# A change to a kernel

A Trainium2 kernel in raw Bass. Each change is traced through the code before it is run; then its result is given, and at the end why.

## The inputs

From the reference program:

~~~python
kernel_name = 'mk_hybrid_d1_jaxref_r4_1fb269'
~~~

The reference program's inputs, by name, type and shape:

~~~text
L0_attn_a_x: float32 [2, 2048, 256]
L0_attn_a_WQ: float32 [256, 256]
L0_attn_a_bQ: float32 [256]
L0_attn_a_WK: float32 [256, 256]
L0_attn_a_bK: float32 [256]
L0_attn_a_WV: float32 [256, 256]
L0_attn_a_bV: float32 [256]
L0_attn_a_WO: float32 [256, 256]
L0_attn_a_bO: float32 [256]
L0_attn_a_WQr: float32 [16, 16]
L0_attn_a_WKr: float32 [16, 16]
L0_attn_b_A_log: float32 [256, 16]
L0_attn_b_D_param: float32 [256]
L0_attn_b_W_bc: float32 [256, 32]
L0_attn_b_W_dt: float32 [256, 64]
L0_attn_b_W_dtproj: float32 [64, 256]
L0_attn_b_b_dtproj: float32 [256]
L0_ffn_router_w: float32 [64, 256]
L0_ffn_w_gate: float32 [64, 256, 192]
L0_ffn_w_up: float32 [64, 256, 192]
L0_ffn_w_down: float32 [64, 192, 256]
L0_ffn_ws_gate_up: float32 [256, 384]
L0_ffn_ws_down: float32 [192, 256]
~~~

## The kernel

This version passes the check below. Parts that the changes do not touch are left out, as marked.

~~~python
from contextlib import ExitStack
import numpy as np
import concourse.bass as bass
from concourse import mybir
F32 = mybir.dt.float32
BF16 = mybir.dt.bfloat16
I32 = mybir.dt.int32
U32 = mybir.dt.uint32
ALU = mybir.AluOpType
ACT = mybir.ActivationFunctionType
AX = mybir.AxisListType
P = 128
BATCH, SEQ, D = 2, 2048, 256
TOK = BATCH * SEQ
TILES = TOK // P
DC = D // P
HEADS, DK = 16, 16
GT = 4
GROUP = GT * P
GROUPS = TOK // GROUP
KT = SEQ // P
QC = SEQ // GROUP
LN_EPS = 1e-5
BANK = 512
EXPERTS, TOP, CAP, FF = 64, 8, 128, 192
FC, FP = 2, 96
ROW = D + EXPERTS
# ... lines 28 to 39 left out
    def sb(self, name, shape, dt=F32):
        return self.ctx.enter_context(self.nc.sbuf_tensor(f"{self.tag}_{name}", shape, dt))
    def ps(self, name, shape, dt=F32):
        return self.ctx.enter_context(self.nc.psum_tensor(f"{self.tag}_{name}", shape, dt))
    def sem(self, name):
        self.sems.append(self.nc.alloc_semaphore(f"{self.tag}_{name}"))
        return self.sems[-1]
# ... lines 47 to 51 left out
    def __init__(self, eng, sem, start=0):
        self.eng, self.sem, self.start, self.n = eng, sem, start, 0
# ... lines 54 to 59 left out
    def __init__(self, eng, turn, a=1, b=0, held=None):
        self.eng, self.turn, self.a, self.b = eng, turn, a, b
# ... lines 62 to 73 left out
def v(x):
    return x.value() if isinstance(x, Step) else x
def early(n, k):
    return isinstance(n, int) and n < k
def turns(eng, body, count, ring, first, last):
    assert (last - first) % ring == 0 and first >= 1
    for n in range(first):
        body(n, n % ring, n // ring, count - 1 - n)
    with eng.Fori(0, (last - first) // ring) as i:
        at = Step(eng, i)
        for n in range(first, first + ring):
            body(at * ring + n, n % ring, at + n // ring, count - last)
    for n in range(last, count):
        body(n, n % ring, n // ring, count - 1 - n)
# ... lines 88 to 111 left out
def phase_qkv(nc, io, x_sb, v_sb, ident, q_dram, k_dram, sums, table):
    with ExitStack() as ctx:
# ... lines 114 to 134 left out
        w_in = m.sem("w_in")
        x_in = m.sem("x_in")
        consts = m.sem("consts")
        cleared = m.sem("cleared")
        blocks = m.sem("blocks")
# ... lines 140 to 147 left out
        turned = m.sem("turned")
# ... lines 149 to 162 left out
        FIRST, LAST = 2, GROUPS - 2
# ... lines 164 to 238 left out
        def _(dve):
# ... lines 240 to 252 left out
            def norm(n):
                own = Chain(dve, dve_own, n * OWN_LN)
                rows = [tile_of(x_sb, v(n * GT) + j) for j in range(GT)]
# ... lines 256 to 341 left out
def phase_attention(nc, v_sb, a_sb, q_dram, k_dram):
    SLOTS = 3
    NH = BATCH * HEADS
    STEPS = QC * KT
    HALF = 8
    GR = STEPS // HALF
    LEAD = KT
    LOADS = 2 * len(Q_PARTS)
    FIRST, LAST = 1, NH - 4
    assert (LAST - FIRST) % SLOTS == 0 and STEPS % SLOTS == 1
    with ExitStack() as ctx:
# ... lines 353 to 369 left out
        O = pO[:, 0:KT * (DK + 1)].rearrange("p (t c d) -> p t c d", c=QC, d=DK + 1)
# ... lines 371 to 373 left out
        consts = m.sem("consts")
# ... lines 375 to 380 left out
        summed = m.sem("summed")
# ... lines 382 to 391 left out
        def heads(eng, head, first=FIRST, last=LAST):
            for n in range(first):
                head(n, n % SLOTS, n // SLOTS, NH - 1 - n)
            with eng.Fori(0, (last - first) // SLOTS) as i:
                at = Step(eng, i)
# ... lines 397 to 451 left out
        def _(act):
# ... lines 453 to 457 left out
            def head(n, s, turn, ahead):
                for g in range(GR):
                    if not (start(n) and g < 2):
                        act.wait_ge(summed, v(GR * n + g - 1))
# ... lines 462 to 471 left out
        def _(dve):
# ... lines 473 to 478 left out
            def negate(n, s):
# ... lines 480 to 483 left out
                dve.tensor_scalar(nm[:, 0, :], mx[:, :], -1.0, None, ALU.mult).then_inc(nm_hi, 1)
                dve.wait_ge(nm_hi, v(n + 1))
                dve.scalar_tensor_tensor(out=nm[:, 1, :], in0=mx[:, :], scalar=-1.0, in1=nm[:, 0, :],
                                         op0=ALU.mult, op1=ALU.subtract).then_inc(nm_ready, 1)
# ... lines 488 to 492 left out
            def normalise(n):
# ... lines 494 to 498 left out
                dve.tensor_tensor(dst.rearrange("p n (c t) d -> p (n c) t d", c=QC),
                                  O[:, :, :, 0:DK].rearrange("p t c d -> p c t d"),
                                  rden[:, :, :].rearrange("p c (t a) -> p c t a", a=1).to_broadcast([P, QC, GT, DK]),
                                  ALU.mult).then_inc(normed, 1)
# ... lines 503 to 525 left out
        def _(pe):
# ... lines 527 to 544 left out
            def values(n, s, g, half):
                if half == 0:
                    pe.wait_ge(expd, v(STEPS * n + HALF * (g + 1)))
# ... lines 548 to 551 left out
                for j in range(QC * half, QC * half + QC):
                    t, c = (HALF * g + j) // QC, j % QC
                    mm = pe.matmul(pA[32 * c:32 * c + DK + 1, :], vh[s][:, t, :],
                                   probs[:, (HALF * g + j) % (2 * HALF), :],
                                   start=(t == 0), stop=(t == KT - 1), skip_group_check=True)
                if half:
                    mm.then_inc(summed, 1)
            def combine(n, last=False):
# ... lines 560 to 564 left out
                for t in range(GT):
                    mm = pe.matmul(O[:, t, :, :].rearrange("p c d -> p (c d)"), acc_sb[:, t * P:(t + 1) * P],
                                   comb[:, :, :].rearrange("p c d -> p (c d)"), start=True, stop=True)
                mm.then_inc(combined, 1)
# ... lines 569 to 603 left out
def phase_attention_out(nc, io, x_sb, a_sb, ident):
    with ExitStack() as ctx:
# ... lines 606 to 608 left out
        rows = m.sb("rows", [P, 2, GT, D])
# ... lines 610 to 612 left out
        w_in = m.sem("w_in")
        staged = m.sem("staged")
        turned = m.sem("turned")
# ... lines 616 to 621 left out
        def _(sp):
            sp.dma_start(wo[:, :, :], io["WO"].rearrange("(c p) n -> p c n", p=P)).then_inc(w_in, 16)
            sp.dma_start(bo[:, :], row_bcast(io["bO"], D)).then_inc(w_in, 16)
        @block.gpsimd
        def _(pool):
            pool.wait_ge(w_in, 32)
            with pool.Fori(0, GROUPS) as g:
                rows_g = x_sb[:, bass.ds(g * GT, GT), :]
                pool.tensor_tensor(rows_g, rows_g,
                                   bo[:, :].rearrange("p (a n) -> p a n", a=1).to_broadcast([P, GT, D]),
                                   ALU.add).then_inc(biased, 1)
        @block.scalar
        def _(act):
            def stage(n, s):
                if not early(n, 2):
                    act.wait_ge(turned, v(n - 1))
                src = a_sb[:, bass.ds(v(n) // QC, 1), :, bass.ds((v(n) % QC) * GT, GT), :]
                act.activation(rows[:, s, :, :].rearrange("p t (h d) -> p h t d", d=DK),
                               src.rearrange("p b h t d -> p (b h) t d"), ACT.Copy).then_inc(staged, 1)
            def group(n, s, turn, ahead):
                act.wait_ge(turned, v(n + 1))
                if not early(n, 2):
                    act.wait_ge(made, v(n * 2 - 2))
                act.activation(aT[:, s, :, :], pT[:, :, :], ACT.Copy).then_inc(aT_ready, 1)
# ... lines 646 to 662 left out
        def _(pe):
            pe.wait_ge(w_in, 32)
            def turn_group(n, s):
# ... lines 666 to 668 left out
                for c in range(DC):
                    for t in range(GT):
                        mm = pe.transpose(pT[:, c, t * P:(t + 1) * P], rows[:, s, t, c * P:(c + 1) * P], ident[:, :])
                mm.then_inc(turned, 1)
            def group(n, s, turn, ahead):
# ... lines 674 to 676 left out
                for j in range(2):
                    if not early(n, 1):
                        pe.wait_ge(added, v(n * 2 + (j - 1)))
                    for t in range(2):
                        for c in range(DC):
                            at = (2 * j + t) * P
                            mm = pe.matmul(pO[:, j, t * D:(t + 1) * D], aT[:, s, c, at:at + P], wo[:, c, :],
                                           start=(c == 0), stop=(c == DC - 1))
                    mm.then_inc(made, 1)
            turn_group(0, 0)
            turns(pe, group, GROUPS, 2, 2, GROUPS - 2)
def phase_route(nc, io, tag, x_sb, ident, table, order, xnT_all):
    G = 4
    N = TILES // G
    HT = TILES // 2
    with ExitStack() as ctx:
        m = Mem(nc, ctx, tag)
        rw = m.sb("rw", [EXPERTS, D])
        rwT = m.sb("rwT", [P, DC, EXPERTS])
        ranki = m.sb("ranki", [P, TILES], I32)
# ... lines 697 to 701 left out
        rows = m.sb("rows", [P, 2, G, ROW])
        xnT = m.sb("xnT", [P, DC, GROUP])
        lg = m.sb("lg", [P, G, EXPERTS])
        less = m.sb("less", [P, G, EXPERTS])
        mx = m.sb("mx", [P, G])
        left = m.sb("left", [P, G, EXPERTS])
        top = m.sb("top", [P, G, TOP])
        mask = m.sb("mask", [P, G, EXPERTS])
        ex = m.sb("ex", [P, G, EXPERTS])
        exm = m.sb("exm", [P, G, EXPERTS])
        den = m.sb("den", [P, G])
        rden = m.sb("rden", [P, G])
        val = m.sb("val", [P, 2, 2, EXPERTS])
# ... lines 715 to 717 left out
        VT = pV[:, 0:2 * P]
        w_in = m.sem("w_in")
        consts = m.sem("consts")
# ... lines 721 to 727 left out
        turned = m.sem("turned")
# ... lines 729 to 740 left out
        FIRST, LAST = 2, N - 2
        @block.sync
        def _(sp):
            sp.dma_start(rw[:, :], io["router_w"]).then_inc(w_in, 16)
            dst = table[0:TOK, :].rearrange("(h t p) c -> p h t c", p=P, h=2)
            def group(n, s, turn, ahead):
                sp.wait_ge(weights, v(n + 1))
                for h in range(2):
                    sp.dma_start(dst[:, h, bass.ds(v(n * 2), 2), :], rows[:, s, 2 * h:2 * h + 2, :])\
                      .then_inc(stored[s], 16)
            turns(sp, group, N, 2, FIRST, LAST)
# ... lines 752 to 754 left out
        def _(pool):
# ... lines 756 to 760 left out
            turns(pool, group, N, 2, FIRST, LAST)
        @block.scalar
        def _(act):
            def copy_xnT(n):
                act.wait_ge(turned, v(n + 1))
                if not early(n, 1):
                    act.wait_ge(logits, v(n))
                act.activation(xnT[:, :, :], pT[:, :, :], ACT.Copy).then_inc(xnT_ready, 1)
                act.activation(xnT_all[:, :, bass.ds(v(n * GROUP), GROUP)], pT[:, :, :], ACT.Copy).then_inc(kept, 1)
# ... lines 770 to 777 left out
            turns(act, group, N, 2, FIRST, LAST)
            act.wait_ge(kept, N)
        @block.vector
        def _(dve):
# ... lines 782 to 784 left out
            dve.tensor_copy(rwT[:, :, :], pT[:, :, 0:EXPERTS]).then_inc(rwT_ready, 1)
# ... lines 786 to 790 left out
            def norm(n, s, turn):
# ... lines 792 to 794 left out
                for q in range(G):
                    dve.tensor_scalar(rows[:, s, q, 0:D], tile_of(x_sb, v(n * 2) + HT * (q // 2) + q % 2),
                                      mom[:, 4, q:q + 1], rstd[:, q:q + 1],
                                      ALU.subtract, ALU.mult).then_inc(xn_ready, 1)
# ... lines 799 to 801 left out
            def group(n, s, turn, ahead):
# ... lines 803 to 810 left out
                dve.tensor_copy(lg[:, :, :].rearrange("p g e -> p (g e)"), pL[:, s, 0:G * EXPERTS]).then_inc(lg_out, 1)
# ... lines 812 to 818 left out
                dve.tensor_tensor(less[:, :, :], lg[:, :, :],
                                  mx[:, :].rearrange("p (g a) -> p g a", a=1).to_broadcast([P, G, EXPERTS]),
# ... lines 821 to 828 left out
                rk = rank[:, :].rearrange("p (h t) -> p h t", h=2)[:, :, bass.ds(v(n * 2), 2)]
                dve.tensor_tensor(val[:, :, :, :].rearrange("p t h e -> p h t e"),
                                  mask[:, :, :].rearrange("p (h t) e -> p h t e", h=2),
                                  rk.rearrange("p h (t a) -> p h t a", a=1).to_broadcast([P, 2, 2, EXPERTS]),
                                  ALU.mult).then_inc(val_ready, 1)
                dve.wait_ge(exp_ready, v(n + 1))
                dve.wait_ge(val_ready, v(n + 1))
                own(dve.tensor_tensor(exm[:, :, :], ex[:, :, :], mask[:, :, :], ALU.mult))
                own.settle()
                own(dve.tensor_reduce(den[:, :], exm[:, :, :], AX.X, ALU.add))
# ... lines 839 to 842 left out
                dve.tensor_tensor(rows[:, s, :, D:ROW], exm[:, :, :],
                                  rden[:, :].rearrange("p (g a) -> p g a", a=1).to_broadcast([P, G, EXPERTS]),
                                  ALU.mult).then_inc(weights, 1)
            def keep_order(n):
                dve.wait_ge(val_turned, v(n + 1))
                dve.tensor_copy(order[:, bass.ds(v(n * 256), 256)], VT).then_inc(val_out, 1)
            moments(0)
            norm(0, 0, 0)
            turns(dve, group, N, 2, FIRST, LAST)
# ... lines 852 to 855 left out
        def _(pe):
            pe.wait_ge(w_in, 16)
            for c in range(DC):
                mm = pe.transpose(pT[:, c, 0:EXPERTS], rw[:, c * P:(c + 1) * P], ident[0:EXPERTS, 0:EXPERTS])
            mm.then_inc(rw_turned, 1)
            pe.wait_ge(rwT_ready, 1)
            def turn_group(n, s):
# ... lines 863 to 865 left out
                for c in range(DC):
                    for q in range(G):
                        mm = pe.transpose(pT[:, c, q * P:(q + 1) * P], rows[:, s, q, c * P:(c + 1) * P], ident[:, :])
                mm.then_inc(turned, 1)
            def logits_of(n, s):
# ... lines 871 to 873 left out
                for q in range(G):
                    for c in range(DC):
                        mm = pe.matmul(pL[:, s, q * EXPERTS:(q + 1) * EXPERTS], xnT[:, c, q * P:(q + 1) * P],
                                       rwT[:, c, :], start=(c == 0), stop=(c == DC - 1))
                mm.then_inc(logits, 1)
            def group(n, s, turn, ahead):
                if ahead:
                    turn_group(n + 1, (s + 1) % 2)
                    logits_of(n + 1, (s + 1) % 2)
                pe.wait_ge(val_ready, v(n + 1))
                if not early(n, 1):
                    pe.wait_ge(val_out, v(n))
                for j in range(2):
                    mm = pe.transpose(VT[:, j * P:(j + 1) * P], val[:, j, :, :].rearrange("p h e -> p (h e)"),
                                      ident[:, :])
                mm.then_inc(val_turned, 1)
            turn_group(0, 0)
            logits_of(0, 0)
# ... lines 892 to 899 stand in the diff
    with ExitStack() as ctx:
        m = Mem(nc, ctx, tag)
        firsts = m.sb("firsts", [P, CAP])
        both = m.sb("both", [EXPERTS, 2 * CAP])
        slots = m.sb("slots", [EXPERTS, CAP])
        sloti = m.sb("sloti", [P, 1], I32)
        slotf = m.sb("slotf", [P, 1])
        found = m.sb("found", [P, EXPERTS])
        empty = m.sb("empty", [P, EXPERTS])
        ids = m.sb("ids", [P, EXPERTS], I32)
        s_wgu = m.sb("s_wgu", [P, DC, 2 * FF])
        s_wd = m.sb("s_wd", [FP, FC, D])
# ... lines 912 to 927 stand in the diff
        pY = m.ps("pY", [P, 2, BANK])
        pI = m.ps("pI", [P, BANK])
        s_bank = [pX[0:FP, 0, :], pX[0:FP, 1, :], pG[0:FP, 0, :], pG[0:FP, 1, :]]
        ids_own = m.sem("ids_own")
        moved = m.sem("moved")
        listed = m.sem("listed")
        ids_turned = m.sem("ids_turned")
        ids_ready = m.sem("ids_ready")
        s_w_in = m.sem("s_w_in")
        s_gated = m.sem("s_gated")
        s_out = m.sem("s_out")
        s_hh_ready = m.sem("s_hh_ready")
# ... lines 940 to 949 stand in the diff
        gated = m.sem("gated")
        silu_ready = m.sem("silu_ready")
        hh_ready = m.sem("hh_ready")
        down = m.sem("down")
# ... lines 954 to 982 stand in the diff
                    rows = x_sb[:, bass.ds(v(n * 2) + HT * h, 2), :]
                    pool.tensor_tensor(rows, rows, s_y[:, h, :].rearrange("p (t d) -> p t d", t=2), ALU.add)\
                        .then_inc(s_added, 1)
            def shared(n, s, turn, ahead):
                for c in range(FC):
                    pool.wait_ge(s_out, v(n * 4 + (c + 3)))
                    if not early(n, 2):
                        pool.wait_ge(s_down, v(n * 2 - 2))
                    pool.tensor_tensor(s_hh[:, s, c, :], s_gu[:, s, c, :], s_gu[:, s, FC + c, :], ALU.mult)\
                        .then_inc(s_hh_ready, 1)
                if not early(n, 1):
                    shared_add(n - 1)
# ... lines 995 to 1027 stand in the diff
        @block.scalar
        def _(act):
            def shared_y(n, h):
                act.wait_ge(s_down, v(n * 2 + (h + 1)))
                if not early(n, 1):
                    act.wait_ge(s_added, v(n * 2 + (h - 1)))
                act.activation(s_y[:, h, :], pY[:, h, :], ACT.Copy).then_inc(s_y_ready, 1)
            def shared(n, s, turn, ahead):
                for f in range(2 * FC):
                    act.wait_ge(s_gated, v(n * 4 + (f + 1)))
                    if not early(n, 2):
                        act.wait_ge(s_hh_ready, v(n * 2 - 2))
                    act.activation(s_gu[:, s, f, :], s_bank[f], ACT.Silu if f < FC else ACT.Copy).then_inc(s_out, 1)
                    if f % 2 and not early(n, 1):
                        shared_y(n - 1, f // 2)
# ... lines 1043 to 1062 stand in the diff
            def largest(out, src):
                for k in range(CAP // TOP):
                    own(dve.max(out[:, k * TOP:(k + 1) * TOP], src))
                    own.settle()
                    if k < CAP // TOP - 1:
                        own(dve.match_replace(src, out[:, k * TOP:(k + 1) * TOP], src, 0.0))
                        own.settle()
            largest(firsts, order[:, :])
            dve.tensor_copy(both[:, 0:CAP], firsts[0:EXPERTS, :]).then_inc(listed, 1)
# ... lines 1072 to 1078 stand in the diff
            own(dve.tensor_scalar(found[:, :], pI[:, 0:EXPERTS], -1.0, float(TOK), ALU.mult, ALU.add))
# ... lines 1080 to 1101 stand in the diff
            def shared_down(n, s, h):
                pe.wait_ge(s_hh_ready, v(n * 2 + 2))
                if not early(n, 1):
                    pe.wait_ge(s_y_ready, v(n * 2 + (h - 1)))
                for q in range(2):
                    for c in range(FC):
                        at = (2 * h + q) * P
                        mm = pe.matmul(pY[:, h, q * D:(q + 1) * D], s_hh[:, s, c, at:at + P], s_wd[:, c, :],
                                       start=(c == 0), stop=(c == FC - 1))
                mm.then_inc(s_down, 1)
            def shared(n, s, turn, ahead):
                for f in range(2 * FC):
                    if not early(n, 1):
                        pe.wait_ge(s_out, v(n * 4 + (f - 3)))
                    for c in range(DC):
                        mm = pe.matmul(s_bank[f], s_wgu[:, c, f * FP:(f + 1) * FP],
                                       xnT_all[:, c, bass.ds(v(n * GROUP), GROUP)],
                                       start=(c == 0), stop=(c == DC - 1))
                    mm.then_inc(s_gated, 1)
                    if f % 2 and not early(n, 1):
                        shared_down(n - 1, (s + 1) % 2, f // 2)
            turns(pe, shared, N, 2, 2, N - 2)
            for h in range(2):
                shared_down(N - 1, (N - 1) % 2, h)
            pe.wait_ge(listed, 2)
# ... lines 1127 to 1168 stand in the diff
        part = m.sb("part", [P, 2, 2, GT, D])
        s_in = [m.sem(f"s_in{s}") for s in range(2)]
        added = m.sem("added")
        stored = m.sem("stored")
        block = ctx.enter_context(nc.Block())
        FIRST, LAST = 2, GROUPS - 2
        def group_of(a, n):
            return a[:, bass.ds(v(n * GT), GT), :]
        @block.sync
        def _(sp):
            def load(n, s):
                if not early(n, 2):
                    sp.wait_ge(added, v((n - 1) * 2))
                for q in range(2):
                    src = sums[q][0:TOK, :].rearrange("(t p) d -> p t d", p=P)
# ... lines 1184 to 1191 left out
            turns(sp, group, GROUPS, 2, FIRST, LAST)
            sp.wait_ge(stored, 16 * GROUPS)
        @block.vector
        def _(dve):
            def group(n, s, turn, ahead):
                dve.wait_ge(s_in[s], v(turn * 32 + 32))
                for q in range(2):
# ... lines 1199 to 1201 left out
                    dve.tensor_tensor(row, row, part[:, s, q, :, :], ALU.add).then_inc(added, 1)
            turns(dve, group, GROUPS, 2, FIRST, LAST)
            dve.wait_ge(added, 2 * GROUPS)
def ffn(nc, io, tag, x_sb, ident, table, sums, out):
    with ExitStack() as ctx:
# ... lines 1207 to 1209 left out
        phase_route(nc, io, tag + "r", x_sb, ident, table, order, xnT_all)
        phase_experts(nc, io, tag + "e", x_sb, ident, order, xnT_all, table, sums)
        if out is not None:
            phase_merge(nc, tag + "m", x_sb, sums, out)
STATES, DT_RANK = 16, 64
BC = 2 * STATES
def phase_ssm_in(nc, io, tag, x_sb, sums, ident, xnT, delta, du, bc3, negA, dcol, sel, bc_dram):
    with ExitStack() as ctx:
# ... lines 1218 to 1245 left out
        w_in = m.sem("w_in")
# ... lines 1247 to 1249 left out
        consts = m.sem("consts")
# ... lines 1251 to 1254 left out
        turned = m.sem("turned")
# ... lines 1256 to 1273 left out
        FIRST, LAST = 2, GROUPS - 2
        def cols(a, n):
            at = bass.ds(v(n * GROUP), GROUP)
            return a[:, :, at] if len(a.shape) == 3 else a[:, at]
        @block.sync
        def _(sp):
            def load(n, s):
                if not early(n, 2):
                    sp.wait_ge(merged, v(n * 2 - 2))
                for q in range(2):
                    src = sums[q][0:TOK, :].rearrange("(t p) d -> p t d", p=P)
                    sp.dma_start(part[:, s, q, :, :], src[:, bass.ds(v(n * GT), GT), :]).then_inc(s_in[s], 16)
            load(0, 0)
            sp.dma_start(wdt[:, :, :], io["W_dt"].rearrange("(c p) r -> p c r", p=P)).then_inc(w_in, 16)
            sp.dma_start(wdp[:, :], io["W_dtproj"]).then_inc(w_in, 16)
            with nc.allow_non_contiguous_dma(reason="short rows of small weights"):
                for r in range(3):
                    sp.dma_start(wbc[:, :, BC * r:BC * r + BC],
                                 io["W_bc"].rearrange("(c p) n -> p c n", p=P)).then_inc(w_in, 16)
                sp.dma_start(bcol[:, :], io["b_dtproj"].rearrange("(c p) -> p c", p=P)).then_inc(w_in, 16)
                sp.dma_start(dcol[:, :], io["D_param"].rearrange("(c p) -> p c", p=P)).then_inc(w_in, 16)
                sp.dma_start(alog[:, :, :], io["A_log"].rearrange("(c p) n -> p c n", p=P)).then_inc(w_in, 16)
            def group(n, s, turn, ahead):
# ... lines 1297 to 1299 left out
                sp.dma_start(bc_dram[:, bass.ds(v(n * GROUP), GROUP)], bc_row[:, s, :]).then_inc(row_stored[s], 16)
            turns(sp, group, GROUPS, 2, FIRST, LAST)
# ... lines 1302 to 1304 left out
        def _(pool):
# ... lines 1306 to 1312 left out
            def merge(n, s, turn):
                pool.wait_ge(s_in[s], v(turn * 32 + 32))
                rows = x_sb[:, bass.ds(v(n * GT), GT), :]
                for q in range(2):
                    if q:
                        pool.wait_ge(merged, v(n * 2 + 1))
                    pool.tensor_tensor(rows, rows, part[:, s, q, :, :], ALU.add).then_inc(merged, 1)
            def product(n):
                pool.wait_ge(delta_ready, v(n + 1))
                pool.wait_ge(xnT_ready, v(n * 2 + 2))
                pool.tensor_tensor(cols(du, n), cols(delta, n), cols(xnT, n), ALU.mult).then_inc(du_ready, 1)
# ... lines 1324 to 1332 left out
            turns(pool, group, GROUPS, 2, FIRST, LAST)
# ... lines 1334 to 1337 left out
        def _(act):
            act.wait_ge(w_in, 16 * 8)
            act.activation(alog[:, :, :], alog[:, :, :], ACT.Exp).then_inc(a_ready, 1)
            def copy_xnT(n):
                act.wait_ge(turned, v(n + 1))
                act.activation(cols(xnT, n), pT[:, :, :], ACT.Copy).then_inc(xnT_ready, 2)
            def group(n, s, turn, ahead):
# ... lines 1345 to 1347 left out
                act.activation(low[:, :], pL[0:DT_RANK, :], ACT.Copy).then_inc(low_ready, 1)
# ... lines 1349 to 1351 left out
                act.activation(bc_hi[:, :], pB[0:3 * BC, :], ACT.Copy).then_inc(hi_ready, 1)
                if not early(n, 2):
                    act.wait_ge(row_stored[s], v(turn * 16))
                act.activation(bc_row[:, s, :], pB[0:BC, :], ACT.Copy).then_inc(row_ready, 1)
                act.wait_ge(hi_ready, v(n + 1))
                act.activation(cols(bc3, n)[0:BC, :], bc_hi[0:BC, :], ACT.Copy).then_inc(hi_placed, 1)
# ... lines 1358 to 1376 left out
        def _(dve):
            dve.wait_ge(a_ready, 1)
            dve.tensor_scalar(negA[:, :, :], alog[:, :, :], -1.0, None, ALU.mult).then_inc(a_ready, 1)
            dve.wait_ge(consts, 1)
            OWN_LN, OWN_BC, OWN_SOFT = 10, 2, 3
            def norm(n):
# ... lines 1383 to 1387 left out
                if not early(n, 1):
                    dve.wait_ge(turned, v(n))
                for j in range(GT):
                    dve.tensor_scalar(xn[:, j, :], tile_of(x_sb, v(n * GT) + j), mom[:, 4, j:j + 1], rstd[:, j:j + 1],
                                      ALU.subtract, ALU.mult).then_inc(xn_ready, 1)
            def group(n, s, turn, ahead):
# ... lines 1394 to 1404 left out
                dve.tensor_copy(cols(bc3, n)[BC:2 * BC, :], bc_mid[BC:2 * BC, :]).then_inc(bc_ready, 1)
# ... lines 1406 to 1423 left out
                dve.tensor_tensor(cols(delta, n), fixed[:, :, :], pos[:, :, :], ALU.add).then_inc(delta_ready, 1)
# ... lines 1425 to 1430 left out
        def _(pe):
            pe.wait_ge(w_in, 16 * 8)
            def turn_group(n):
# ... lines 1434 to 1436 left out
                for c in range(DC):
                    for q in range(GT):
                        mm = pe.transpose(pT[:, c, q * P:(q + 1) * P], xn[:, q, c * P:(c + 1) * P], ident[:, :])
                mm.then_inc(turned, 1)
            def group(n, s, turn, ahead):
# ... lines 1442 to 1444 left out
                for c in range(DC):
                    mm = pe.matmul(pL[0:DT_RANK, :], wdt[:, c, :], cols(xnT, n)[:, c, :],
                                   start=(c == 0), stop=(c == DC - 1))
                mm.then_inc(projected, 1)
                if not early(n, 1):
                    pe.wait_ge(bc_ready, v(n * 2))
                for c in range(DC):
                    mm = pe.matmul(pB[0:3 * BC, :], wbc[:, c, :], cols(xnT, n)[:, c, :],
                                   start=(c == 0), stop=(c == DC - 1))
                mm.then_inc(projected, 1)
# ... lines 1455 to 1457 left out
                for c in range(DC):
                    mm = pe.matmul(pD[:, c, :], wdp[:, c * P:(c + 1) * P], low[:, :], start=True, stop=True)
                mm.then_inc(dt_done, 1)
# ... lines 1461 to 1464 left out
def phase_scan(nc, tag, ident, xnT, delta, du, bc3, negA, dcol, sel, bc_dram):
# ... lines 1466 to 1472 left out
    with ExitStack() as ctx:
# ... lines 1474 to 1482 left out
        pY = m.ps("pY", [P, DC, BANK])
        consts = m.sem("consts")
# ... lines 1485 to 1493 left out
        summed = m.sem("summed")
        y_ready = m.sem("y_ready")
# ... lines 1496 to 1505 left out
        def at(b, k):
# ... lines 1507 to 1530 left out
        def _(pool):
            for i, sem in enumerate(from_one):
                pool.memset(begun[:, i:i + 1], 0.0).then_inc(sem, 1)
            pool.memset(begun[:, 7:8], 0.0).then_inc(consts, 1)
            def inputs(b, k):
# ... lines 1536 to 1545 left out
                pool.tensor_tensor(bh[k % H_RING][:, :, :], du[:, :, col(b, k)],
                                   b_sb[s][:, :].rearrange("p (a n) -> p a n", a=1).to_broadcast([P, DC, SPAN]),
                                   ALU.mult).then_inc(bx_ready, 1)
            def outputs(b, k):
# ... lines 1550 to 1553 left out
                pool.wait_ge(summed, b * STEPS + ((0 if before is None else before + 1) + 1))
                pool.tensor_tensor(hc[hc_slot(k)][:, :, :], bh[k % H_RING][:, :, :],
                                   c_sb[i % C_RING][:, :].rearrange("p (a n) -> p a n", a=1)
                                   .to_broadcast([P, DC, SPAN]), ALU.mult).then_inc(hc_pool, 1)
# ... lines 1558 to 1566 left out
        def _(act):
# ... lines 1568 to 1575 left out
            def keep(b, k):
                act.wait_ge(h_ready, b * (DC * STEPS) + (DC * (k + 1) + 1))
                act.activation(carry[:, :, k % STATES:k % STATES + 1], bh[k % H_RING][:, :, SPAN - 1:SPAN],
                               ACT.Copy).then_inc(kept, 1)
# ... lines 1580 to 1587 left out
        def _(dve):
            dve.wait_ge(consts, 1)
            def scans(b, k):
# ... lines 1591 to 1594 left out
                for c in range(DC):
                    i = DC * k + c
                    dve.wait_ge(decay_ready, b * (DC * STEPS) + (i + 1))
                    dve.tensor_tensor_scan(bh[k % H_RING][:, c, :], pD[:, i % D_RING, :], bh[k % H_RING][:, c, :],
                                           0.0 if k < STATES else carry[:, c, n:n + 1],
                                           ALU.mult, ALU.add).then_inc(h_ready, 1)
# ... lines 1601 to 1624 left out
        def _(pe):
# ... lines 1626 to 1631 left out
            def total(b, k):
# ... lines 1633 to 1639 left out
                for c in range(DC):
                    mm = pe.matmul(pY[:, c, :], ident[:, :], hc[hc_slot(k)][:, c, :],
# ... lines 1642 to 1651 left out
def phase_ssm_out(nc, tag, x_sb, yT, ident):
    with ExitStack() as ctx:
        m = Mem(nc, ctx, tag)
        y = m.sb("y", [P, 2, DC, 2 * P])
        pY = m.ps("pY", [P, 2, BANK])
        staged = m.sem("staged")
        turned = m.sem("turned")
# ... lines 1659 to 1669 left out
        def _(dve):
            def pair(n, s, turn, ahead):
                dve.wait_ge(turned, v(n + 1))
                rows = x_sb[:, bass.ds(v(n * 2), 2), :]
# ... lines 1674 to 1678 left out
        def _(pe):
            def pair(n, s, turn, ahead):
# ... lines 1681 to 1683 left out
                for t in range(2):
                    for c in range(DC):
                        mm = pe.transpose(pY[:, s, t * D + c * P:t * D + (c + 1) * P],
# ... lines 1687 to 1703 left out
def build(nc, io, out):
    q_dram = nc.dram_tensor("query_parts", [3, BATCH * D, SEQ], BF16, kind="Internal").ap()
    k_dram = nc.dram_tensor("key_parts", [3, BATCH * D, SEQ], BF16, kind="Internal").ap()
    table = nc.dram_tensor("token_table", [TOK + P, ROW], F32, kind="Internal").ap()
    sums = [nc.dram_tensor(f"expert_sum{i}", [TOK + P, D], F32, kind="Internal").ap() for i in range(4)]
    nc.disable_value_cache = True
    with ExitStack() as ctx:
        m = Mem(nc, ctx, "all")
        ident = m.sb("ident", [P, P])
# ... lines 1713 to 1728 left out
def kernel(**inputs):
# ... lines 1730 to 1732 left out
    arrays, io = {}, {}
    for prefix, names in NAMES.items():
        for name in names:
            a = np.ascontiguousarray(inputs[prefix + name])
            arrays[f"in_{name}"] = a
            io[name] = nc.dram_tensor(f"in_{name}", a.shape, mybir.dt.from_np(a.dtype), kind="ExternalInput").ap()
# ... lines 1739 to 1742 left out
~~~

## The check

Each version is built for the chip and then run in the instruction-level simulator with its race detector on. The run must end, and the outputs must be finite and agree with the reference within bounds. A version can fail by a data race, a semaphore race, a deadlock, NaN or inf, wrong values, a read of memory that it has not written, or a refusal by the build. The simulator fills memory that was never written with NaN and refuses most reads of bytes that still belong to an earlier tile. The race detector takes semaphore waits and drains, with what follows from them, as order. Queue order serves between TensorE's matmuls and transposes, except in the row-tile case below; on another engine it does not order a compute instruction's write after an earlier compute instruction's read, whatever the distance. It also counts as data races, when nothing orders them, two engines on one PSUM bank and 32-partition quadrant, reads included; two matmuls from different row tiles of one tiling mode into one bank and quadrant; and two Pool instructions in which different Q7 cores both read or both write the same 16 partitions, the cores being counted from each operand's start partition. A wait on an engine's compute instruction covers its earlier compute instructions. Most reads of SBUF or PSUM bytes last written under another tensor's name are refused, padding included.

## Change 1, to the kernel above

~~~diff
--- before.py
+++ after.py
@@ -892,8 +892,9 @@
             turns(pe, group, N, 2, FIRST, LAST)
 def phase_experts(nc, io, tag, x_sb, ident, order, xnT_all, table, sums):
     R = 6
+    WR = 10
     LEAD = 4
-    HALF = 16 * R // 2
+    REST = FF - P
     G = 4
     N = TILES // G
     HT = TILES // 2
@@ -912,16 +913,12 @@
         s_gu = m.sb("s_gu", [FP, 2, 2 * FC, GROUP])
         s_hh = m.sb("s_hh", [FP, 2, FC, GROUP])
         s_y = m.sb("s_y", [P, 2, 2 * D])
-        wg = m.sb("wg", [P, R, DC, FF])
-        wu = m.sb("wu", [P, R, DC, FF])
-        wd = m.sb("wd", [FP, R, FC, D])
-        idx = [m.sb(f"idx{s}", [P, 1], I32) for s in range(R)]
+        wgu = m.sb("wgu", [P, WR, 2, DC, FF])
+        wd = m.sb("wd", [P, WR, 2, D])
         xg = [m.sb(f"xg{s}", [P, ROW]) for s in range(R)]
-        zero = m.sb("zero", [P, 1], I32)
-        stood = m.sb("stood", [P, 2], I32)
         xT = m.sb("xT", [P, 2, DC * P])
-        sg = m.sb("sg", [FP, 2, FC * P])
-        hh = m.sb("hh", [FP, 2, FC * P])
+        sg = m.sb("sg", [P, 2, 2, P])
+        hh = m.sb("hh", [P, 2, 2, P])
         y = [m.sb(f"y{s}", [P, D]) for s in range(R)]
         pX = m.ps("pX", [P, 2, BANK])
         pG = m.ps("pG", [P, 2, BANK])
@@ -940,10 +937,9 @@
         s_down = m.sem("s_down")
         s_y_ready = m.sem("s_y_ready")
         s_added = m.sem("s_added")
-        w_in = [m.sem(f"w_in{s}") for s in range(R)]
+        w_in = [m.sem(f"w_in{s}") for s in range(WR)]
         consts = m.sem("consts")
-        stands = m.sem("stands")
-        idx_ready = m.sem("idx_ready")
+        padded = m.sem("padded")
         x_in = [m.sem(f"x_in{s}") for s in range(R)]
         turned = m.sem("turned")
         xT_ready = m.sem("xT_ready")
@@ -954,29 +950,27 @@
         y_ready = m.sem("y_ready")
         summed = [m.sem(f"summed{s}") for s in range(2)]
         block = ctx.enter_context(nc.Block())
-        FIRST = R + 1
-        LAST = FIRST + (EXPERTS - FIRST - LEAD) // R * R
         @block.sync
         def _(sp):
             sp.dma_start(s_wgu[:, :, :], io["ws_gate_up"].rearrange("(c p) n -> p c n", p=P)).then_inc(s_w_in, 16)
             sp.dma_start(s_wd[:, :, :], io["ws_down"].rearrange("(c p) n -> p c n", p=FP)).then_inc(s_w_in, 16)
-            def expert(n, s, turn, ahead):
-                if isinstance(n, int) and n == R:
+            sp.wait_ge(padded, 1)
+            for n in range(EXPERTS):
+                w = n % WR
+                if n == WR:
                     sp.wait_ge(listed, 1)
                     sp.dma_start(both[:, CAP:2 * CAP], firsts[EXPERTS:P, :]).then_inc(moved, 16)
-                if not early(n, R):
-                    sp.wait_ge(down, v(n - (R - 1)))
-                for name, tile in (("w_gate", wg), ("w_up", wu)):
-                    sp.dma_start(tile[:, s, :, :], io[name][bass.ds(v(n), 1), :, :]
-                                 .rearrange("e (p c) f -> p (e c) f", c=DC)).then_inc(w_in[s], 16)
-                sp.dma_start(wd[:, s, :, :], io["w_down"][bass.ds(v(n), 1), :, :]
-                             .rearrange("e (p c) f -> p (e c) f", c=FC)).then_inc(w_in[s], 16)
-            turns(sp, expert, EXPERTS, R, FIRST, LAST)
+                if n >= WR:
+                    sp.wait_ge(down, n - WR + 1)
+                for k, name in enumerate(("w_gate", "w_up")):
+                    sp.dma_start(wgu[:, w, k, :, :], io[name][n].rearrange("(p c) f -> p c f", c=DC)).then_inc(w_in[w], 16)
+                sp.dma_start(wd[:, w, 0, :], io["w_down"][n, 0:P, :]).then_inc(w_in[w], 16)
+                sp.dma_start(wd[0:REST, w, 1, :], io["w_down"][n, P:FF, :]).then_inc(w_in[w], 16)
         @block.gpsimd
         def _(pool):
-            pool.memset(zero[:, :], 0).then_inc(consts, 1)
+            pool.memset(wd[REST:P, :, 1, :], 0.0).then_inc(padded, 1)
+            pool.memset(hh[REST:P, :, 1, :], 0.0).then_inc(padded, 1)
             pool.iota(sloti[:, :], [[0, 1]], base=0, channel_multiplier=1).then_inc(consts, 1)
-            pool.wait_ge(consts, 2)
             def shared_add(n):
                 for h in range(2):
                     pool.wait_ge(s_y_ready, v(n * 2 + (h + 1)))
@@ -995,33 +989,24 @@
             turns(pool, shared, N, 2, 2, N - 2)
             shared_add(N - 1)
             pool.wait_ge(ids_ready, 1)
-            def stand(k):
-                return pool.tensor_tensor(stood[:, k:k + 1], zero[:, :], zero[:, :], ALU.add)
-            def gather(n, s, turn):
-                pool.tensor_tensor(idx[s][:, :], ids[:, bass.ds(v(n), 1)], zero[:, :], ALU.add).then_inc(idx_ready, 1)
-                pool.wait_ge(idx_ready, v(n + 1))
-                if not early(n, R):
-                    pool.wait_ge(y_ready, v(n - (R - 1)))
-                stand(0)
-                pool.indirect_dma_start(out=xg[s][:, :], out_offset=None, in_=table[:, :],
-                                        in_offset=bass.IndirectOffsetOnAxis(ap=idx[s][:, 0:1], axis=0))\
-                    .then_inc(x_in[s], 16)
-            def expert(n, s, turn, ahead):
-                if not early(n, 2):
-                    pool.wait_ge(summed[s % 2], v(turn * HALF + 16 * (s // 2)))
-                if ahead >= LEAD:
-                    gather(n + LEAD, (s + LEAD) % R, turn + (s + LEAD) // R)
-                pool.wait_ge(y_ready, v(n + 1))
-                if not early(n, 1):
-                    pool.wait_ge(stands, v(n))
-                stand(1).then_inc(stands, 1)
-                pool.indirect_dma_start(out=sums[s % 2][:, :],
-                                        out_offset=bass.IndirectOffsetOnAxis(ap=idx[s][:, 0:1], axis=0),
-                                        in_=y[s][:, :], in_offset=None, compute_op=ALU.add)\
-                    .then_inc(summed[s % 2], 16)
+            def gather(n):
+                if n >= R:
+                    pool.wait_ge(y_ready, n - R + 1)
+                pool.indirect_dma_start(out=xg[n % R][:, :], out_offset=None, in_=table[:, :],
+                                        in_offset=bass.IndirectOffsetOnAxis(ap=ids[:, n:n + 1], axis=0))\
+                    .then_inc(x_in[n % R], 16)
             for n in range(LEAD):
-                gather(n, n, 0)
-            turns(pool, expert, EXPERTS, R, FIRST, LAST)
+                gather(n)
+            for n in range(EXPERTS):
+                if n + LEAD < EXPERTS:
+                    gather(n + LEAD)
+                pool.wait_ge(y_ready, n + 1)
+                if n >= 2:
+                    pool.wait_ge(summed[n % 2], 16 * (n // 2))
+                pool.indirect_dma_start(out=sums[n % 2][:, :],
+                                        out_offset=bass.IndirectOffsetOnAxis(ap=ids[:, n:n + 1], axis=0),
+                                        in_=y[n % R][:, :], in_offset=None, compute_op=ALU.add)\
+                    .then_inc(summed[n % 2], 16)
             pool.wait_ge(s_added, 2 * N)
             for q in range(2):
                 pool.wait_ge(summed[q], 16 * EXPERTS // 2)
@@ -1043,20 +1028,20 @@
             turns(act, shared, N, 2, 2, N - 2)
             for h in range(2):
                 shared_y(N - 1, h)
-            def copy_x(n, q):
-                act.wait_ge(turned, v(n + 1))
-                if not early(n, 2):
-                    act.wait_ge(gated, v(n - 1))
-                act.activation(xT[:, q, :], pX[:, q, 0:DC * P], ACT.Copy).then_inc(xT_ready, 1)
-            def expert(n, s, turn, ahead):
-                if ahead:
-                    copy_x(n + 1, (s + 1) % 2)
-                act.wait_ge(gated, v(n + 1))
-                if not early(n, 2):
-                    act.wait_ge(hh_ready, v(n - 1))
-                act.activation(sg[:, s % 2, :], pG[0:FP, s % 2, 0:FC * P], ACT.Silu).then_inc(silu_ready, 1)
-            copy_x(0, 0)
-            turns(act, expert, EXPERTS, R, FIRST, LAST)
+            def copy_x(n):
+                act.wait_ge(turned, n + 1)
+                if n >= 2:
+                    act.wait_ge(gated, n - 1)
+                act.activation(xT[:, n % 2, :], pX[:, n % 2, 0:DC * P], ACT.Copy).then_inc(xT_ready, 1)
+            copy_x(0)
+            for n in range(EXPERTS):
+                if n + 1 < EXPERTS:
+                    copy_x(n + 1)
+                act.wait_ge(gated, n + 1)
+                if n >= 2:
+                    act.wait_ge(hh_ready, 2 * (n - 1))
+                act.activation(sg[:, n % 2, 0, :], pG[:, n % 2, 0:P], ACT.Silu).then_inc(silu_ready, 1)
+                act.activation(sg[REST:P, n % 2, 1, :], pG[0:REST, n % 2, 2 * P:3 * P], ACT.Silu).then_inc(silu_ready, 1)
         @block.vector
         def _(dve):
             own = Chain(dve, ids_own)
@@ -1072,7 +1057,7 @@
             dve.wait_ge(listed, 1)
             dve.wait_ge(moved, 16)
             largest(slots, both[:, :])
-            dve.wait_ge(consts, 2)
+            dve.wait_ge(consts, 1)
             dve.tensor_copy(slotf[:, :], sloti[:, :]).then_inc(listed, 1)
             dve.wait_ge(ids_turned, 1)
             dve.wait_ge(listed, 2)
@@ -1080,22 +1065,25 @@
             own(dve.tensor_scalar(empty[:, :], pI[:, 0:EXPERTS], 0.0, slotf[:, 0:1], ALU.is_equal, ALU.mult))
             own.settle()
             dve.tensor_tensor(ids[:, :], found[:, :], empty[:, :], ALU.add).then_inc(ids_ready, 1)
-            def weigh(n, s, turn):
-                dve.wait_ge(down, v(n + 1))
-                if not early(n, R):
-                    dve.wait_ge(summed[s % 2], v(turn * HALF + (16 * (s // 2 + 1) - HALF)))
-                dve.tensor_scalar(y[s][:, :], pY[:, s % 2, 0:D], xg[s][:, bass.ds(v(n + D), 1)], None,
+            def weigh(n):
+                dve.wait_ge(down, n + 1)
+                if n >= R:
+                    dve.wait_ge(summed[n % 2], 16 * ((n - R) // 2 + 1))
+                dve.tensor_scalar(y[n % R][:, :], pY[:, n % 2, 0:D], xg[n % R][:, D + n:D + n + 1], None,
                                   ALU.mult).then_inc(y_ready, 1)
-            def expert(n, s, turn, ahead):
-                dve.wait_ge(silu_ready, v(n + 1))
-                if not early(n, 2):
-                    dve.wait_ge(down, v(n - 1))
-                dve.tensor_tensor(hh[:, s % 2, :], sg[:, s % 2, :], pG[0:FP, s % 2, FC * P:2 * FC * P],
+            dve.wait_ge(padded, 2)
+            for n in range(EXPERTS):
+                q = n % 2
+                dve.wait_ge(silu_ready, 2 * n + 1)
+                if n >= 2:
+                    dve.wait_ge(down, n - 1)
+                dve.tensor_tensor(hh[:, q, 0, :], sg[:, q, 0, :], pG[:, q, P:2 * P], ALU.mult).then_inc(hh_ready, 1)
+                dve.wait_ge(silu_ready, 2 * n + 2)
+                dve.tensor_tensor(hh[0:REST, q, 1, :], sg[REST:P, q, 1, :], pG[REST:P, q, 2 * P:3 * P],
                                   ALU.mult).then_inc(hh_ready, 1)
-                if not early(n, 1):
-                    weigh(n - 1, (s - 1) % R, turn + (s - 1) // R)
-            turns(dve, expert, EXPERTS, R, FIRST, LAST)
-            weigh(EXPERTS - 1, (EXPERTS - 1) % R, (EXPERTS - 1) // R)
+                if n >= 1:
+                    weigh(n - 1)
+            weigh(EXPERTS - 1)
         @block.tensor
         def _(pe):
             pe.wait_ge(s_w_in, 32)
@@ -1127,42 +1115,41 @@
             pe.transpose(pI[:, 0:EXPERTS], slots[:, :], ident[0:EXPERTS, 0:EXPERTS]).then_inc(ids_turned, 1)
             pe.wait_ge(s_out, 4 * N)
             pe.wait_ge(s_y_ready, 2 * N)
-            def turn_x(n, s, turn):
-                pe.wait_ge(x_in[s], v(turn * 16 + 16))
-                if not early(n, 2):
-                    pe.wait_ge(xT_ready, v(n - 1))
-                cols = xg[s][:, 0:D].rearrange("t (p c) -> t c p", c=DC)
+            def turn_x(n):
+                pe.wait_ge(x_in[n % R], 16 * (n // R + 1))
+                if n >= 2:
+                    pe.wait_ge(xT_ready, n - 1)
+                cols = xg[n % R][:, 0:D].rearrange("t (p c) -> t c p", c=DC)
                 for c in range(DC):
-                    mm = pe.transpose(pX[:, s % 2, c * P:(c + 1) * P], cols[:, c, :], ident[:, :])
+                    mm = pe.transpose(pX[:, n % 2, c * P:(c + 1) * P], cols[:, c, :], ident[:, :])
                 mm.then_inc(turned, 1)
-            def down_product(n, s):
-                pe.wait_ge(hh_ready, v(n + 1))
-                if not early(n, 2):
-                    pe.wait_ge(y_ready, v(n - 1))
-                for c in range(FC):
-                    mm = pe.matmul(pY[:, s % 2, 0:D], hh[:, s % 2, c * P:(c + 1) * P], wd[:, s, c, :],
-                                   start=(c == 0), stop=(c == FC - 1))
+            def down_product(n):
+                pe.wait_ge(hh_ready, 2 * (n + 1))
+                if n >= 2:
+                    pe.wait_ge(y_ready, n - 1)
+                for c in range(2):
+                    mm = pe.matmul(pY[:, n % 2, 0:D], hh[:, n % 2, c, :], wd[:, n % WR, c, :],
+                                   start=(c == 0), stop=(c == 1))
                 mm.then_inc(down, 1)
-            def expert(n, s, turn, ahead):
-                if ahead:
-                    turn_x(n + 1, (s + 1) % R, turn + (s + 1) // R)
-                pe.wait_ge(xT_ready, v(n + 1))
-                pe.wait_ge(w_in[s], v(turn * 48 + 48))
-                if not early(n, 2):
-                    pe.wait_ge(hh_ready, v(n - 1))
-                for k, w in enumerate((wg, wu)):
-                    cols = w[:, s, :, :].rearrange("p c (f k) -> p c k f", k=FC)
-                    for f in range(FC):
-                        for c in range(DC):
-                            at = (FC * k + f) * P
-                            mm = pe.matmul(pG[0:FP, s % 2, at:at + P], cols[:, c, f, :],
-                                           xT[:, s % 2, c * P:(c + 1) * P], start=(c == 0), stop=(c == DC - 1))
+            turn_x(0)
+            pe.wait_ge(padded, 2)
+            for n in range(EXPERTS):
+                w, q = n % WR, n % 2
+                if n + 1 < EXPERTS:
+                    turn_x(n + 1)
+                pe.wait_ge(xT_ready, n + 1)
+                pe.wait_ge(w_in[w], 64 * (n // WR + 1))
+                if n >= 2:
+                    pe.wait_ge(hh_ready, 2 * (n - 1))
+                for k in range(3):
+                    for c in range(DC):
+                        cols = wgu[:, w, k, c, 0:P] if k < 2 else wgu[:, w, :, c, P:FF]
+                        mm = pe.matmul(pG[:, q, k * P:(k + 1) * P], cols, xT[:, q, c * P:(c + 1) * P],
+                                       start=(c == 0), stop=(c == DC - 1))
                 mm.then_inc(gated, 1)
-                if not early(n, 1):
-                    down_product(n - 1, (s - 1) % R)
-            turn_x(0, 0, 0)
-            turns(pe, expert, EXPERTS, R, FIRST, LAST)
-            down_product(EXPERTS - 1, (EXPERTS - 1) % R)
+                if n >= 1:
+                    down_product(n - 1)
+            down_product(EXPERTS - 1)
 def phase_merge(nc, tag, x_sb, sums, out):
     with ExitStack() as ctx:
         m = Mem(nc, ctx, tag)
~~~

### Trace

1. The hunks in order.
- Constants: `WR = 10` and `REST = 64` arrive; `HALF` goes.
- Buffers: `wg`, `wu` become `wgu [P,10,2,2,192]`. `wd` becomes `[P,10,2,256]`. `sg`, `hh` become `[P,2,2,128]`. `idx`, `zero`, `stood` go.
- Semaphores: ten `w_in`; `padded` is new; `stands` and `idx_ready` go.
- Sync: unrolled loads, four DMAs per expert.
- Pool: two memsets for padding; gathers and scatters index through `ids[:, n:n+1]`.
- Scalar: two Silu instructions per expert, so `silu_ready` counts 2 per expert.
- Vector: `consts` wait falls to 1; two products per expert, so `hh_ready` counts 2; `weigh` unrolled.
- Tensor: three column blocks in one bank of `pG`; the down product contracts over 128 rows twice.

2. Space. `wgu` takes 10·2·2·192·4 = 30720 bytes per partition against 18432 for the old pair. `wd` takes 20480 against 12288. The growth is 20480 bytes. The printed experts tiles, with `x_sb`, `ident`, `order` and `xnT_all` at their likely sizes, come to about 182000 bytes, under the roughly 208 KiB usable. The lines that allocate the outer tiles are left out, so the exact total cannot be formed, but the margin looks wide.

3. Does the new weight layout compute the same function? `"(p c) f -> p c f"` places feature 2p+c at partition p, chunk c. `turn_x` views `xg` as `"t (p c) -> t c p"`, the same split. Blocks k=0 and k=1 take columns 0:128 of gate and of up. Block k=2 takes `wgu[:, w, :, c, P:FF]`, a 2 by 64 stationary of 128 columns: gate 128..191 land on output partitions 0..63 and up 128..191 on 64..127. `wd[:, w, 0, :]` holds rows 0..127 and `wd[0:REST, w, 1, :]` rows 128..191. The hidden index agrees throughout, so the values are right.

4. Is the padding written before it is read? `hh[REST:P, :, 1, :]` and `wd[REST:P, :, 1, :]` are memset by Pool under those names. PE waits `padded` 2 before its expert loop, so the 128-row contraction reads zeros there. The loads write only partitions 0..63 of chunk 1, so they do not erase the padding. Nothing remains unwritten.

5. Operand rules. The second Silu reads PSUM partitions 0..63 and writes SBUF 64..127. The second product has inputs `sg[REST:P]` in SBUF and `pG[REST:P]` in PSUM, both starting at 64, with output at 0. One input is from PSUM, which the Trainium skill's PSUM page allows, and only one tensor input is from SBUF, so the Vector page's two-quadrant hazard does not arise. The Pool memsets touch SBUF only. The three-dimensional stationary is one start address with step/count pairs after dim 0, a form the SBUF page describes; whether the builder wants it flat is not printed.

6. Load ring by hand. n=0..9 fill slots 0..9 after `padded` 1. At n=10 the `both` DMA is issued after `listed` 1, which DVE reaches without needing any expert. Then `down` 1 is awaited, and slot 0's second load follows. PE waits 64·(10//10+1) = 128 on `w_in[0]`. At n=63, w=3: Sync waits `down` 54, PE waits 64·7 = 448, and slot 3 has loads at n=3,13,...,63, seven of them. `down` for n-10 is reached only after PE's own wait on that slot's previous total, so old and new counts do not mix.

7. Gathers and scatters. The gather at iteration n=2 is for expert 6, slot 0: it waits `y_ready` 1, the weigh of expert 0, which is after PE's transposes of that slot. The scatter at n=2 waits `summed[0]` 16, so the two accumulates into `sums[0]` are ordered. At n=6, `weigh` waits `summed[0]` 16·(0+1), the scatter out of `y[0]`. At n=63 the scatter waits 16·31 on `summed[1]`, with 31 earlier scatters there. The `idx` copies are gone, and `ids` is never rewritten after `ids_ready`, so removing `stand` and its waits leaves no reader uncovered. Pool blocks at iteration n on `y_ready` n+1, with gathers through n+4 issued, so PE can proceed.

8. Reuse of `pG`, `sg`, `hh`. At n=2 PE waits `hh_ready` 2, both products of expert 0; each follows the matching Silu. Scalar waits the same before rewriting `sg`. DVE waits `down` 1 before rewriting `hh` bank 0. Across experts the reuse is covered.

9. Within one expert, can Scalar and Vector sit on one bank together? `pG` is `[P, 2, BANK]` with BANK 512 fp32, so `pG[:, q, ...]` is a single 2 KiB bank, and all three 128-column blocks lie in it. Take n=0, q=0. Scalar waits `gated` 1, then issues:
`act.activation(sg[:, n % 2, 0, :], pG[:, n % 2, 0:P], ACT.Silu).then_inc(silu_ready, 1)`
and then
`act.activation(sg[REST:P, n % 2, 1, :], pG[0:REST, n % 2, 2 * P:3 * P], ACT.Silu)`.
Vector does
`dve.wait_ge(silu_ready, 2 * n + 1)`, a wait for 1, met when only the first Silu is done, and then reads `pG[:, q, P:2 * P]` on partitions 0..127.
At that moment Scalar's second Silu reads the same bank on partitions 0..63, quadrants 0 and 1. Is anything between them? Scalar waits on nothing between its two Silus. Vector's wait for `silu_ready` 2 stands after its first product, not before. So neither access is ordered against the other.

10. Could disjoint columns save it? The columns are 128..255 and 256..383, but the PSUM page says two engines on one bank and quadrant collide, reads against reads included, whatever the columns. The check counts that as a data race. The old code had one Silu over both chunks and a product that waited for it, so the pair never met. The second product waits for `silu_ready` 2n+2, hence it is clear; only the first one conflicts. The pattern recurs at n=1 in bank 1 and at every expert through n=63.

11. Weighing. Values, padding, counts and slot reuse hold on the printed lines. A build refusal over the three-dimensional stationary is possible but unsupported. The certain fault is the unordered pair of PSUM reads of `pG` bank 0, quadrants 0 and 1, met at expert 0 by Scalar's second Silu and Vector's first product. The forecast is a data race, reported as a PSUM bank conflict.

Verdict before the run: it fails with a data race (chance of passing: 4 in 100).

### Result

The version was refused by the build.

~~~text
AssertionError: matmul: the stationary operand (lhsT) lowers to [[7680, 128], [384, 2], [1, 64]], which must be a [K, M] pattern with exactly one free dimension (got 3 dims including the partition dim); slice or rearrange lhsT so its free dims merge (the compiler back end: "RHS AP can only have one free dimension")
  line 1708, in build: ffn(nc, io, "f1", x_sb, ident, table, sums[0:2], None)
  line 1198, in ffn: phase_experts(nc, io, tag + "e", x_sb, ident, order, xnT_all, table, sums)
  line 1087, in phase_experts: @block.tensor
  line 1147, in _: mm = pe.matmul(pG[:, q, k * P:(k + 1) * P], cols, xT[:, q, c * P:(c + 1) * P],
~~~

## Trying a fix

The build refuses the gate product's stationary. For k=2, `wgu[:, w, :, c, P:FF]` has steps 384 over 2 projections and 1 over 64 columns: gate's tail ends at 192, so the free dimensions cannot merge. The change's layout `[P, WR, 2, DC, FF]` set this off. The repair here puts both tails side by side; splitting each load keeps three full-width blocks. Six DMAs then give 96 per expert.

Two faults stand behind it. Steps 9 and 10 found Scalar's second Silu and Vector's first product on one bank; Vector must await both Silus. Pool's memsets start at partition 64, so Q7 cores 0 to 3 write 64..127, while `iota` from partition 0 gives those to cores 4 to 7 with no wait between; `padded` 2 must come first.

~~~diff
--- before.py
+++ after.py
@@ -914,5 +914,5 @@
         s_hh = m.sb("s_hh", [FP, 2, FC, GROUP])
         s_y = m.sb("s_y", [P, 2, 2 * D])
-        wgu = m.sb("wgu", [P, WR, 2, DC, FF])
+        wgu = m.sb("wgu", [P, WR, DC, 2 * FF])
         wd = m.sb("wd", [P, WR, 2, D])
         xg = [m.sb(f"xg{s}", [P, ROW]) for s in range(R)]
@@ -964,5 +964,8 @@
                     sp.wait_ge(down, n - WR + 1)
                 for k, name in enumerate(("w_gate", "w_up")):
-                    sp.dma_start(wgu[:, w, k, :, :], io[name][n].rearrange("(p c) f -> p c f", c=DC)).then_inc(w_in[w], 16)
+                    src = io[name][n].rearrange("(p c) f -> p c f", c=DC)
+                    tail = 2 * P + k * REST
+                    sp.dma_start(wgu[:, w, :, k * P:(k + 1) * P], src[:, :, 0:P]).then_inc(w_in[w], 16)
+                    sp.dma_start(wgu[:, w, :, tail:tail + REST], src[:, :, P:FF]).then_inc(w_in[w], 16)
                 sp.dma_start(wd[:, w, 0, :], io["w_down"][n, 0:P, :]).then_inc(w_in[w], 16)
                 sp.dma_start(wd[0:REST, w, 1, :], io["w_down"][n, P:FF, :]).then_inc(w_in[w], 16)
@@ -971,4 +974,5 @@
             pool.memset(wd[REST:P, :, 1, :], 0.0).then_inc(padded, 1)
             pool.memset(hh[REST:P, :, 1, :], 0.0).then_inc(padded, 1)
+            pool.wait_ge(padded, 2)
             pool.iota(sloti[:, :], [[0, 1]], base=0, channel_multiplier=1).then_inc(consts, 1)
             def shared_add(n):
@@ -1075,9 +1079,8 @@
             for n in range(EXPERTS):
                 q = n % 2
-                dve.wait_ge(silu_ready, 2 * n + 1)
+                dve.wait_ge(silu_ready, 2 * (n + 1))
                 if n >= 2:
                     dve.wait_ge(down, n - 1)
                 dve.tensor_tensor(hh[:, q, 0, :], sg[:, q, 0, :], pG[:, q, P:2 * P], ALU.mult).then_inc(hh_ready, 1)
-                dve.wait_ge(silu_ready, 2 * n + 2)
                 dve.tensor_tensor(hh[0:REST, q, 1, :], sg[REST:P, q, 1, :], pG[REST:P, q, 2 * P:3 * P],
                                   ALU.mult).then_inc(hh_ready, 1)
@@ -1139,11 +1142,10 @@
                     turn_x(n + 1)
                 pe.wait_ge(xT_ready, n + 1)
-                pe.wait_ge(w_in[w], 64 * (n // WR + 1))
+                pe.wait_ge(w_in[w], 96 * (n // WR + 1))
                 if n >= 2:
                     pe.wait_ge(hh_ready, 2 * (n - 1))
                 for k in range(3):
                     for c in range(DC):
-                        cols = wgu[:, w, k, c, 0:P] if k < 2 else wgu[:, w, :, c, P:FF]
-                        mm = pe.matmul(pG[:, q, k * P:(k + 1) * P], cols, xT[:, q, c * P:(c + 1) * P],
+                        mm = pe.matmul(pG[:, q, k * P:(k + 1) * P], wgu[:, w, c, k * P:(k + 1) * P], xT[:, q, c * P:(c + 1) * P],
                                        start=(c == 0), stop=(c == DC - 1))
                 mm.then_inc(gated, 1)
~~~

Every stationary is now 128 adjacent columns, with gate's tail at 256..319 and up's at 320..383, so the output partitions keep their meaning. `wgu` keeps its 30720 bytes. Six loads add 96 per turn, and the last count for slot 3 is 672. Vector touches `pG` only after both Silus, and `iota` follows both memsets. The added waits rest on increments that need nothing later. A further build refusal in the unrolled Pool or Scalar code remains possible. Chance of passing: 84 in 100.

The patched version passed the check.

The run confirms that the repacked stationary builds and that the whole version passes; it was not run on a chip. No run tested the `silu_ready` or `padded` hunk alone, so neither race is proven. The patch cures the refused operand and keeps three full-width blocks. It gives up the overlap of Vector's first product with Scalar's second Silu, and splits each gate and up load in two.

## Why change 1 failed

The builder wants a matmul's stationary operand to lower to one partition dimension and one free dimension. The rule comes from the message, which quotes the compiler back end. Before the change the operand was `cols[:, c, f, :]` out of `"p c (f k) -> p c k f"`: 96 columns at a constant step of 2, so one free dimension.

Two further rules bear on races that no run reported. Two engines may not be on one PSUM bank and quadrant unordered, reads included; before, a single Silu covered both chunks and the product waited for it. Two Pool instructions may not let different Q7 cores write the same 16 partitions unordered; before, `zero` and `sloti` both started at partition 0.

On a chip. The build refuses this version, so no program exists and nothing reaches a chip.

The trace in hindsight. Step 5 left the deciding question open: it said that whether the builder wants the operand flat is not printed. It leaned on the SBUF page's form for engine operands in general; by the message, what the builder accepts as `lhsT` is narrower. The strides could be formed from the printed shapes. Step 11 then ranked the refusal as "possible but unsupported" and forecast a data race, which was wrong: the build refused the version before any race could be met.

Steps 9 and 10 describe a second fault by the check's rule, but no run showed it. In the patched version Vector waits for both Silus before its first product.

No step compared the padding memsets, which start at partition 64, with the `iota` over all 128. Counted from each start, core 0 and core 4 both write partitions 64..79 with no wait between, likely another race, also not run. The patched version adds `pool.wait_ge(padded, 2)` there.

To carry over. When a change makes a matmul's stationary operand from a slice with a further dimension left in, write out its step and count pairs and check that the free dims merge into one. Ask this before looking for races, since a refusal by the build is met first.
